# A change to a kernel

A Trainium2 kernel in raw Bass. Each change is traced through the code before it is run; then its result is given, and at the end why.

## The inputs

From the reference program:

~~~python
kernel_name = 'mk_gps_d1_gnn_r8_09e7db'
~~~

The reference program's inputs, by name, type and shape:

~~~text
x: float32 [6250, 512]
src: int32 [100000]
dst: int32 [100000]
L0_gnn_W_src: float32 [512, 512]
L0_gnn_b_src: float32 [512]
L0_gnn_W_dst: float32 [512, 512]
L0_gnn_b_dst: float32 [512]
L0_gnn_W_val: float32 [512, 512]
L0_gnn_b_val: float32 [512]
L0_gnn_attn_l: float32 [8, 64]
L0_gnn_attn_r: float32 [8, 64]
L0_mix_Wq: float32 [512, 512]
L0_mix_Wk: float32 [512, 512]
L0_mix_Wv: float32 [512, 512]
L0_mix_Wo: float32 [512, 512]
L0_mix_omega_q: float32 [64, 64]
L0_mix_omega_k: float32 [64, 64]
L0_ffn_gate_w: float32 [1, 512, 8]
L0_ffn_experts: float32 [8, 512, 512]
~~~

## The kernel

This version passes the check below. Parts that the changes do not touch are left out, as marked.

~~~python
import concourse.bass as bass
from concourse import mybir
from contextlib import ExitStack
FP32 = mybir.dt.float32
INT32 = mybir.dt.int32
BF16 = mybir.dt.bfloat16
ALU = mybir.AluOpType
ACT = mybir.ActivationFunctionType
AX = mybir.AxisListType
N, D = 6250, 512
E = 100000
H, F = 8, 64
P = 125
T = N // P
ET = E // P
KC = D // 128
GT = 2 * P
G = N // GT
C = H // 2
NCH = 16
B = 128
CT = -(-E // (NCH * B))
CL = CT * B
NT = NCH * CT
EQ = NT * B
NE = -(-E // B)
NI = 7
NR = NT // NI
REST = E - (NR - 1) * NI * B
X = 8
CAP = N // X
SLOT = 112
XT = 7
XR = SLOT * XT
ROWS = X * XR
RING = 32
FIRST = 11
AROWS = 4
PAIRS = 8
WPAIRS = 32
BEHIND = 3
LAG = 5
NXI = 6
NXM = 3
LOGLAG = 2
EARLY = 5
R1W, R2W = 26024, 16384
F1 = F + 1
DV = H * F1
NX = XT
AHEAD = 5
XA = X * XT
QN = 4
TS = 10
NOBODY = 1.0e6
TC = 8
TP = ET // TC
HALF = T // 2
TB = 4
NB = -(-CT // TB)
EPS_LN = 1e-5
EPS_PHI = 1e-8
FCLAMP = 50.0
FAR = -1.0e30
BITS = 30
SINK = 8
SCALE = F ** -0.5
def block_tiles(k):
    return sum(c * CT + g < NE for g in range(TB * k, min(TB * k + TB, CT)) for c in range(NCH))
def logits_by(k):
    return sum(block_tiles(j) for j in range(k, NB, 2))
class Steps:
    def __init__(self, eng, sem, passed=None):
        self.passed = passed
        self.eng, self.sem, self.base, self.n, self.i, self.per = eng, sem, 0, 0, 0, 0
    def loop(self, i, per):
        if self.per == 0:
            self.base += self.n
        self.n, self.i, self.per = 0, i, per
    def end(self, trips):
        assert self.n == self.per, (self.n, self.per)
        self.base, self.n, self.i, self.per = self.base + trips * self.per, 0, 0, 0
    def done(self, ins, apart=False):
        self.n += 1
        ins.then_inc(self.sem, 1)
        self.eng.wait_ge(self.sem, self.i * self.per + self.base + self.n)
        if apart:
            self.eng.sem_inc(self.passed, 1)
def trips(eng, n, trip):
    trip(0)
    with eng.Fori(1, n) as i:
        trip(i)
def staggered(eng, ends_of, blocks, stages, steps=None, per=0):
    def step(c, lo, hi):
        for n, f in stages:
            if n == 0:
                if c < T:
                    blocks(c, lo, hi)
            elif n <= c < T + n:
                f(c - n)
    e_ = ends_of(0)
    for c in range(LAG):
        step(c, e_[c], e_[c + 1])
    if steps:
        steps.n -= per * LAG
    with eng.Fori(1, T // LAG) as i:
        if steps:
            steps.loop(i, per * LAG)
        e_ = ends_of(LAG * i)
        for k in range(LAG):
            for n, f in stages:
                if n == 0:
                    blocks(LAG * i + k, e_[k], e_[k + 1])
                else:
                    f(LAG * i + k - n)
    if steps:
        steps.end(T // LAG)
    for c in range(T, T + LAG):
        step(c, None, None)
def rev(a):
    return a[:, ::-1]
def gps_layer(nc, x, srcT, dstT, dst, W_src, b_src, W_dst, b_dst, W_val, b_val, attn_l, attn_r,
              Wq, Wk, Wv, Wo, omega_q, omega_k, gate_w, experts, out):
    ctx = ExitStack()
    with ctx:
        def sb(name, shape, dt=FP32):
            return ctx.enter_context(nc.sbuf_tensor(name, shape, dt))
        def sem(name):
            return ctx.enter_context(nc.semaphore(name))
        def dram(name, shape):
            return nc.dram_tensor(name, shape, FP32, kind="Internal").ap()
        el_tab = dram("el_tab", (N, H))
        er_tab = dram("er_tab", (N, H))
        val_tab = dram("val_tab", (N, DV))
        xm_tab = dram("xm_tab", (N, D))
        er_starts = dram("er_starts", (EQ, H))
        src_nat = dram("src_nat", (EQ,))
        R = sb("R", [128, R1W + R2W])
        R1, R2 = R[:, 0:R1W], R[:, R1W:R1W + R2W]
        xnT_all = R1[:, 0:KC * N].rearrange("p (k n) -> p k n", k=KC)
        scan_d = R1[:, 0:CL]
        scan_x = R1[:, CL:2 * CL]
        scan_m = R1[:, 2 * CL:3 * CL]
        scan_p = R1[:, 3 * CL:4 * CL + 1]
        acc = R1[0:P, 0:AROWS * D].rearrange("p (t n) -> p t n", t=AROWS)
        accd = R1[0:P, 4200:4200 + T * H].rearrange("p (t h) -> p t h", t=T)
        stat = R1[0:P, 4600:4600 + 2 * T].rearrange("p (t n) -> p t n", t=T)
        rcnt = sb("rcnt", [P, T])
        rcnt_ = rcnt[:, :]
        EWLO = R2W - NT * H
        EW = R2[:, EWLO:R2W].rearrange("p (t h) -> p t h", h=H)
        EW2 = R2[:, EWLO:R2W].rearrange("p (u h) -> p u h", h=2 * H)
        WS = [R2[:, 6400 + 2048 * i:8448 + 2048 * i].rearrange("p (k n) -> p k n", k=KC) for i in range(4)]
        w_vg, w_k, w_v, w_q = WS
        w_o = WS[0]
        RLO = R1W + EWLO - RING * DV
        ring = R[:, RLO:RLO + RING * DV].rearrange("p (s n) -> p s n", s=RING)
        assert RLO >= 3 * CL and RLO + FIRST * DV > 4 * CL
        ELP = R2[:, 0:NT * H].rearrange("p (g c h) -> p g c h", c=NCH, h=H)
        ert = R2[:, 8448:8448 + NT * H].rearrange("p (g c h) -> p g c h", c=NCH, h=H)
        tops = rcnt_[0:TP, 0:TC].bitcast(INT32)
        topf, top_hi, top_lo = [rcnt_[0:TP, TC * k:TC * k + TC] for k in (1, 2, 3)]
        p_starts, t_iota = R2[0:TP, 2500:2500 + P + 1], R2[0:TP, 2700:2700 + T]
        past = R2[0:TP, 0:TC * (P + 1)].rearrange("p (c q) -> p c q", c=TC)
        in_p = R2[0:TP, 1010:1010 + TC * P].rearrange("p (c q) -> p c q", c=TC)
        in_t = R2[0:TP, 2050:2050 + TC * T].rearrange("p (c q) -> p c q", c=TC)
        lt_sb = [R2[0:2 * H, 14592 + GT * s_:14592 + GT * s_ + GT] for s_ in range(2)]
        look = R2[0:P, 0:ET * H]
        exp_w = R2[:, 0:X * KC * D].rearrange("p (e k n) -> p e k n", e=X, k=KC)
        s_wsrc = R2[:, 6400:8448].rearrange("p (k n) -> p k n", k=KC)
        s_wdst = R2[:, 8448:10496].rearrange("p (k n) -> p k n", k=KC)
        s_prod = R2[:, 10496:12544].rearrange("p (k n) -> p k n", k=KC)
        s_al = R2[:, 12544:13056]
        s_ar = R2[:, 13056:13568]
        s_bs = R2[:, 13568:14080]
        s_bd = R2[:, 14080:14592]
        src_i = sb("src_i", [128, ET], INT32)
        dst_i = sb("dst_i", [128, NI * B], INT32)
        negdst_ = sb("negdst", [128, ET])
        negdst = negdst_[:, 0:NT]
        src_f = src_i[0:P, :].bitcast(FP32)
        src_turned = dst_i[:, 0:NI * P].bitcast(FP32).rearrange("p (j n) -> p j n", j=NI)
        src_rows = dst_i[0:NR, :].bitcast(FP32)
        src_cols, negdst_cols = [a_.rearrange("p (q i) -> p i q", i=NI) for a_ in (src_i[:, 0:NT], negdst)]
        elr_all = negdst_[0:P, :].rearrange("p (a t h) -> p a t h", a=2, h=H)
        ident = sb("ident", [128, 128])
        ones = sb("ones", [128, 128])
        halves = sb("halves", [128, 128])
        before = sb("before", [128, 128])
        omk = sb("omk", [128, 128])
        omq = sb("omq", [128, 128])
        half2 = sb("half2", [128, 2])
        bval = R2[0:P, 15632:16144]
        welr = R2[:, 16144:16208].rearrange("p (k n) -> p k n", k=KC)
        belr = R2[0:P, 16208:16224]
        gw = sb("gw", [128, KC, X])
        eps = sb("eps", [128, 1])
        kvb = R1[:, 25000:25512].rearrange("p (c n) -> p c n", c=C)
        kob = R1[:, 25512:26024].rearrange("p (c n) -> p c n", c=C)
        blank = R1[:, 25000:25000 + CT * H]
        kvacc = sb("kvacc", [128, 2, 258])
        pairs = sb("pairs", [1, T + 2], INT32)
        def pairs_of(eng_type, c):
            _, v_ = nc.values_load_multi_w_load_instructions(pairs[0:1, bass.ds(c, LAG + 1)], engines=(eng_type,),
                                                             min_val=0, max_val=NE // 2 - 1)
            return v_
        work = sb("work", [128, 6400])
        def wk(a, n):
            return work[:, a:a + n]
        x_in = [wk(1024 * b, 1024).rearrange("p (j n) -> p j n", j=2) for b in range(NXI)]
        ln_st6 = [wk(6144 + 12 * b, 12).rearrange("p (j n) -> p j n", j=2) for b in range(2)]
        ln_mv = [wk(6168 + 4 * b, 4).rearrange("p (j n) -> p j n", j=2) for b in range(2)]
        ln_std = [wk(6176 + 2 * b, 2) for b in range(2)]
        ln_rstd = [wk(6180 + 2 * b, 2) for b in range(2)]
        st6 = wk(4128, 12).rearrange("p (j n) -> p j n", j=2)
        mv = wk(4140, 4).rearrange("p (j n) -> p j n", j=2)
        xT = [wk(1000 * b, 1000).rearrange("p (k n) -> p k n", k=KC) for b in range(2)]
        ts = wk(2000, 1000)
        ts3 = ts.rearrange("p (k n) -> p k n", k=KC)
        ts2 = wk(3000, 1000)
        ts23 = ts2.rearrange("p (k n) -> p k n", k=KC)
        phi = wk(4000, 1024).rearrange("p (j n) -> p j n", j=2)
        vext = wk(5024, 1032).rearrange("p (j c n) -> p j c n", j=2, c=C)
        nk = wk(6056, 16).rearrange("p (j n) -> p j n", j=2)
        vout = R2[0:P, 14592:14592 + 2 * DV].rearrange("p (j n) -> p j n", j=2)
        vout4 = vout.rearrange("p j (h f) -> p j h f", h=H)
        xm = [a_.rearrange("p (j n) -> p j n", j=2) for a_ in (wk(0, 1024), wk(1024, 1024), R2[:, 14850:15874])]
        rq = wk(2048, 1000)
        attnT = [wk(3048 + 1000 * b, 1000).rearrange("p (k n) -> p k n", k=KC) for b in range(2)]
        targets = [work[:, 5048 + 512 * b:5560 + 512 * b].rearrange("p (g c h) -> p g c h", c=NCH, h=H) for b in range(2)]
        negdst_rows = work[0:NR, 4048:4048 + NI * B]
        ends, chunk_of, spread = wk(3700, 4), wk(3704, NCH), wk(3720, 4 * NCH).rearrange("q (k c) -> q k c", k=NCH)
        candv, cfl, last_max, spare = wk(3784, 2 * NCH), wk(3816, 2), wk(3820, NB), wk(5500, TB * B)
        onehot = [wk(2112 + 128 * s, P) for s in range(2)]
        absd = [wk(2368 + 128 * s, P) for s in range(2)]
        iota_f = wk(2912, 2 * P).rearrange("p (b n) -> p b n", b=2)
        one250 = wk(2750, 1)
        zrow = wk(2752, 160)
        thr = wk(3266, 1)
        cmp = wk(3272, NT // 2)
        cnt = wk(3674, 2)
        xmb = wk(0, 4 * D).rearrange("p (j n) -> p j n", j=4)
        xn2b = wk(5500, D)
        stds = wk(6024, 2)
        den = wk(4150, H)
        xT6 = wk(4200, 500)
        xT63 = xT6.rearrange("p (k n) -> p k n", k=KC)
        gK, gA, gB, sel, win, pre, cnt_t, keep = [work[0:P, a_:a_ + T * X]
                                                  for a_ in (5100, 2600, 2200, 3000, 3400, 4000, 4400, 5500)]
        gT, hits = wk(5900, 4 * P), wk(3000, 4 * P)
        found, trial, miss, trialw = wk(4800, 1), wk(4802, 1), wk(4804, 1), wk(4810, P)
        same = omk
        slot_s = sb("slot_s", [P, T], INT32)
        slot_g = sb("slot_g", [P, T], INT32)
        noff = sb("noff", [P, T])
        tb = [sb(f"tb{i}", [P, T]) for i in range(3)]
        sm = sb("sm", [P, 8, X])
        smi = sb("smi", [NCH, 1, 1], INT32)
        xsn = [work[0:SLOT, D * s:D * (s + 1)] for s in range(2)]
        xsT = [work[:, 1024 + 448 * s:1472 + 448 * s] for s in range(2)]
        xs = [R1[0:SLOT, D * q:D * (q + 1)] for q in range(NX)]
        ys = [R1[0:SLOT, D * (NX + q):D * (NX + q + 1)] for q in range(NX)]
        hot_b = R1[0:P, 8192:8192 + T * SLOT].rearrange("p (t b) -> p t b", t=T)
        hot_a = R1[0:P, 14000:14000 + T * QN * XA].rearrange("p (t q a) -> p t q a", t=T, q=QN)
        qty = work[0:P, 1920:1920 + T * QN].rearrange("p (t q) -> p t q", q=QN)
        xst = work[0:SLOT, 2200:2200 + QN * XA]
        xs_tok = work[0:SLOT, 2430:2430 + XA].bitcast(INT32)
        iota_b = work[0:P, 4940:4940 + SLOT]
        ps = ctx.enter_context(nc.psum_tensor("ps", [128, 8, 512], FP32))
        weights = ps[:, 5, :].rearrange("p (s h) -> p s h", h=H)
        weights2 = ps[:, 5, :].rearrange("p (u h) -> p u h", h=2 * H)
        def two(b, rows=128):
            return ps[0:rows, b:b + 2, 0:500]
        def chunk(b, k, lo, n, rows=128):
            return ps[0:rows, b + k // 2, (k % 2) * GT + lo:(k % 2) * GT + lo + n]
        names = """elr_params omega_params xn_ready xnT_ready elr_ready idx_loaded val_params proj_params consts_ready
            row_ready er_zeroed er_ready heads_in el_written pe_passed lt_psum lt_copied ln_var ln_std elr_psum v_psum vg_read lq_psum edge_psum er_started ert_loaded xm_ready wo_psum
            attn_ready sp_passed xm_back x1_ready x1_kept
            block_summed experts_loaded y_ready xs_normed xs_transposed
            pool_step pool_passed tops_loaded node_ready tops_below tops_psum looked_up_a looked_up_b starts_moved edge_rows iota_ready
            weights_kept tile_free vals_ready slots_ready hots_ready onehot_free acc_free welr_ready
            xn_transposed fq_read kt_psum lq_read vg_psum v_copied fk_read fk_psum kt_copied qt_psum
            phi_ready kv_added kv_psum qt_copied fq_psum kvb_ready phiq_ready qkv_psum el_added spread_ready cand_psum fold_psum fold_kept targets_ready seg_t_psum negdst_ready
            f_psum cmp_ready weights_ready weights_psum hi_ready msg_ready onehot_ready xT6_ready
            gate_read gate_psum xn2_ready xn2_transposed col_ready col_psum cnt_ready cnt_psum pre_ready
            pre_psum gA_ready gT_psum xsT_copied y_psum act_step var_ready std_ready kexp_done qexp_done dst_t_copied
            er_t_copied shifted dve_step dve_passed dve_misc""".split()
        S = {n: sem(n) for n in names}
        logits_in = [sem(f"logits_in{q}") for q in range(2)]
        x_loaded = [sem(f"x_loaded{b}") for b in range(NXI)]
        xT_loaded = [sem(f"xT_loaded{b}") for b in range(2)]
        val_written = [sem(f"val_written{j}") for j in range(2)]
        xm_in = [sem(f"xm_in{j}") for j in range(NXM)]
        xm_out = [sem(f"xm_out{j}") for j in range(NXM)]
        gathered = [sem(f"gathered{q}") for q in range(PAIRS)]
        xs_loaded = [sem(f"xs_loaded{q}") for q in range(NX)]
        out_written = [sem(f"out_written{q}") for q in range(NX)]
        def by_tile(tab):
            return tab.rearrange("(p t) n -> p t n", t=T)
        def tile_rows(tab, t):
            return by_tile(tab)[:, bass.ds(t, 1), :].rearrange("p a n -> p (a n)")
        def pair_rows(tab, g):
            return by_tile(tab)[:, bass.ds(2 * g, 2), :]
        def rows(tab, t):
            return tab[bass.ds(t * P, P), :]
        block = ctx.enter_context(nc.Block())
        @block.sync
        def _(sp_):
            eng = sp_
            wv4 = "(k p) n -> p k n"
            def load_x(g):
                if g >= NXI:
                    eng.wait_ge(S["xn_transposed"], g - NXI + 1)
                eng.dma_start(x_in[g % NXI][0:P, :, :], by_tile(x)[:, 2 * g:2 * g + 2, :]).then_inc(x_loaded[g % NXI], 16)
            el_v, er_v = by_tile(el_tab), by_tile(er_tab)
            def store_el(g):
                eng.wait_ge(S["elr_ready"], g + 1)
                eng.dma_start(el_v[:, 2 * g:2 * g + 2, :], elr_all[:, 0, 2 * g:2 * g + 2, :]).then_inc(S["el_written"], 16)
# ... lines 319 to 353 left out
            def load_xT(g, b, used):
                if used is not None:
                    eng.wait_ge(S["v_psum"], used)
                eng.dma_start(xT[b], xnT_all[:, :, bass.ds(g * GT, GT)]).then_inc(xT_loaded[b], 16)
            def store_val(g, b):
                for j in range(2):
                    eng.wait_ge(S["vg_read"], 2 * g + j + 1)
                    eng.dma_start(tile_rows(val_tab, 2 * g + j), vout[:, j, :]).then_inc(val_written[j], 16)
            load_xT(0, 0, None)
            def trip(i):
                load_xT(2 * i + 1, 1, 4 * i)
                store_val(2 * i, 0)
                load_xT(2 * i + 2, 0, 4 * i + 2)
                store_val(2 * i + 1, 1)
            trip(0)
            with nc.allow_non_contiguous_dma(reason="32-byte rows"):
                eng.dma_start(er_starts.rearrange("(p a r) h -> p a (r h)", p=128, a=16),
                              blank.unsqueeze(1).to_broadcast([128, 16, CT * H])).then_inc(S["er_zeroed"], 16)
                eng.wait_ge(S["edge_psum"], 2)
                eng.dma_start(dst_i[0:NR - 1, :], dst[0:E - REST].rearrange("(p n) -> p n", n=NI * B)).then_inc(S["heads_in"], 16)
                eng.dma_start(dst_i[NR - 1:NR, 0:REST], dst[E - REST:E].rearrange("(p n) -> p n", p=1)).then_inc(S["heads_in"], 16)
            eng.wait_ge(S["er_ready"], 1)
            with nc.allow_non_contiguous_dma(reason="32-byte rows"):
                eng.dma_start(er_v, elr_all[:, 1, :, :]).then_inc(S["heads_in"], 16)
            with eng.Fori(1, G // 2) as i:
                trip(i)
            store_val(G - 1, 0)
            eng.wait_ge(S["lq_psum"], G)
            eng.dma_start(w_o, Wo.rearrange(wv4, p=128)).then_inc(S["proj_params"], 16)
            for j in range(2):
                eng.wait_ge(val_written[j], 16 * G)
            eng.wait_ge(S["er_started"], 16 * T + 16)
            eng.dma_start(er_starts[0:NCH, :], sm[0:NCH, 0, :]).then_inc(S["ert_loaded"], 16)
            eng.wait_ge(S["ert_loaded"], 16)
            eng.dma_start(R2[:, 8448:8448 + NT * H], er_starts.rearrange("(p r) h -> p (r h)", p=128)).then_inc(S["ert_loaded"], 16)
            def load_x_again(g, b, u):
                if not isinstance(u, int) or u >= 1:
                    eng.wait_ge(xm_out[b], 16 * u)
                eng.dma_start(xm[b][0:P, :, :], pair_rows(x, g)).then_inc(xm_in[b], 16)
            def trip(i):
                for k in range(2 * NXM):
                    load_x_again(2 * NXM * i + k, k % NXM, 2 * i + k // NXM)
            eng.wait_ge(S["phiq_ready"], G)
            trips(eng, G // (2 * NXM), trip)
            load_x_again(G - 1, 0, G // NXM)
            for b in range(NXM):
                eng.wait_ge(xm_out[b], 16 * len(range(b, G, NXM)))
            eng.wait_ge(S["wo_psum"], 2 * G)
            eng.wait_ge(S["attn_ready"], G)
            def hold(sem_, value):
                eng.wait_ge(sem_, value)
                eng.sem_inc(S["sp_passed"], 1)
            def load_xm(t):
                hold(S["xm_back"], 16 * t)
                eng.dma_start(xmb[0:P, bass.ds(t % 4, 1), :].rearrange("p a n -> p (a n)"), rows(xm_tab, t)).then_inc(S["xm_back"], 16)
            def store_x1(t):
                hold(S["x1_ready"], t + 1)
                hold(S["x1_kept"], 16 * t)
                eng.dma_start(rows(out, t), acc[:, bass.ds(t % AROWS, 1), :].rearrange("p a n -> p (a n)")).then_inc(S["x1_kept"], 16)
            for t in range(4):
                load_xm(t)
            for t in range(3):
                store_x1(t)
            with eng.Fori(4, T) as t:
                hold(S["x1_ready"], t - 3)
                load_xm(t)
                store_x1(t - 1)
            store_x1(T - 1)
            eng.wait_ge(S["block_summed"], T)
            eng.wait_ge(S["acc_free"], T + 2)
            for e_ in range(X):
                eng.dma_start(exp_w[:, e_, :, :], experts[e_].rearrange(wv4, p=128)).then_inc(S["experts_loaded"], 16)
            eng.wait_ge(S["x1_kept"], 16 * T)
            for q in range(NX):
                eng.wait_ge(out_written[q], 16 * X)
        @block.gpsimd
        def _(eng):
            st = Steps(eng, S["pool_step"], S["pool_passed"])
            node, start, nxt = noff[:, :], tb[0][:, :], tb[1][:, :]
            st.done(eng.iota(node, pattern=[[1, T]], base=0, channel_multiplier=T, allow_small_or_imprecise_dtypes=True))
            st.done(eng.iota(p_starts, pattern=[[T, P + 1]], base=0, channel_multiplier=0, allow_small_or_imprecise_dtypes=True))
            st.done(eng.iota(t_iota, pattern=[[1, T]], base=0, channel_multiplier=0, allow_small_or_imprecise_dtypes=True))
            st.done(eng.memset(nxt, float(E)))
            st.done(eng.memset(ones[:, :], 1.0))
            eng.sem_inc(S["node_ready"], 1)
            for t_ in (omk, omq):
                st.done(eng.memset(t_[:, :], 0.0))
            eng.sem_inc(S["consts_ready"], 1)
            for t_ in (ident[:, :], halves[:, :], half2[:, :], before[:, :]):
                st.done(eng.memset(t_, 0.0))
            for t_ in (kvb, kob, kvacc):
                st.done(eng.memset(t_[:, :, :], 0.0))
            st.done(eng.memset(eps[:, :], EPS_LN))
            st.done(eng.affine_select(out=ident[:, :], in_=ident[:, :], compare_op=ALU.not_equal, fill=1.0, base=0,
                                      pattern=[[-1, 128]], channel_multiplier=1))
            st.done(eng.affine_select(out=before[:, :], in_=before[:, :], compare_op=ALU.is_ge, fill=1.0, base=0,
                                      pattern=[[-1, 128]], channel_multiplier=1))
            for r in range(2):
                st.done(eng.memset(halves[F * r:F * r + F, F * r:F * r + F], 1.0))
                st.done(eng.memset(half2[F * r:F * r + F, r:r + 1], 1.0))
            eng.sem_inc(S["consts_ready"], 1)
            eng.wait_ge(S["row_ready"], 1)
            for t in range(T):
                eng.indirect_dma_start(out=look[:, P * t:P * t + P].bitcast(INT32), out_offset=None, in_=dst.rearrange("(a b) -> a b", b=P),
                                       in_offset=bass.IndirectOffsetOnAxis(ap=slot_g[:, t:t + 1], axis=0))\
                    .then_inc(S["looked_up_a" if t < HALF else "looked_up_b"], 16)
            eng.wait_ge(S["row_ready"], 2)
            eng.wait_ge(S["el_written"], 16 * G)
            eng.wait_ge(S["edge_rows"], 6)
            st.done(eng.memset(ELP[:, CT - (NT - NE):CT, NCH - 1, :], 0.0))
            def gather_logits(k):
                if k + 2 < NB:
                    eng.wait_ge(logits_in[k % 2], 16 * logits_by(k + 2))
                for g in range(TB * k, min(TB * k + TB, CT)):
                    for c in range(NCH):
                        t = c * CT + g
                        if t >= NE:
                            continue
                        eng.indirect_dma_start(out=ELP[:, g, c, :], out_offset=None, in_=el_tab[:, :],
                                               in_offset=bass.IndirectOffsetOnAxis(ap=src_i[:, t:t + 1], axis=0)).then_inc(logits_in[k % 2], 16)
            for k in range(NB - 1, NB - 1 - EARLY, -1):
                gather_logits(k)
            eng.wait_ge(S["heads_in"], 80)
            eng.indirect_dma_start(out=sm[0:NCH, 0, :], out_offset=None, in_=er_tab[:, :],
                                   in_offset=bass.IndirectOffsetOnAxis(ap=smi[0:NCH, 0, 0:1], axis=0)).then_inc(S["er_started"], 16)
            eng.wait_ge(S["er_zeroed"], 16)
            eng.wait_ge(S["row_ready"], 3)
            eng.wait_ge(S["er_ready"], 1)
            for t in range(T):
                eng.indirect_dma_start(out=er_starts[:, :], out_offset=bass.IndirectOffsetOnAxis(ap=slot_s[:, t:t + 1], axis=0),
                                       in_=elr_all[:, 1, t, :], in_offset=None,
                                       bounds_check=EQ - 1, oob_is_err=False).then_inc(S["er_started"], 16)
            for k in range(NB - 1 - EARLY, -1, -1):
                gather_logits(k)
            eng.wait_ge(S["xm_ready"], 2 * G)
            eng.wait_ge(S["wo_psum"], 2 * G)
            eng.wait_ge(S["er_t_copied"], NB)
            st.done(eng.iota(iota_f.rearrange("p b n -> p (b n)"), pattern=[[1, 2 * P]], base=0, channel_multiplier=0, allow_small_or_imprecise_dtypes=True))
            st.done(eng.memset(one250[:, :], float(2 * P)))
            st.done(eng.memset(zrow[:, :], 0.0))
            st.done(eng.iota(thr[:, :], pattern=[[0, 1]], base=P, channel_multiplier=P, allow_small_or_imprecise_dtypes=True))
            st.done(eng.iota(iota_b, pattern=[[1, SLOT]], base=0, channel_multiplier=0, allow_small_or_imprecise_dtypes=True))
            st.done(eng.iota(sm[:, 4, :], pattern=[[XR, X]], base=0, channel_multiplier=0, allow_small_or_imprecise_dtypes=True))
            st.done(eng.iota(noff[:, :], pattern=[[P, T]], base=ROWS, channel_multiplier=1, allow_small_or_imprecise_dtypes=True))
            eng.sem_inc(S["iota_ready"], 1)
            for j in range(2):
                eng.wait_ge(val_written[j], 16 * G)
            eng.wait_ge(S["seg_t_psum"], 3 * NB)
            def gather_pair(u):
                for s in range(2):
                    slot = (2 * u + s + FIRST) % RING
                    if 2 * u + s < RING and slot < FIRST:
                        eng.wait_ge(S["shifted"], min((RLO + slot * DV + DV - 1 - 3 * CL) // (TB * B) + 2, NB))
                    eng.indirect_dma_start(out=ring[:, slot, :], out_offset=None, in_=val_tab[:, :],
                                           in_offset=bass.IndirectOffsetOnAxis(ap=src_i[:, 2 * u + s:2 * u + s + 1], axis=0))\
                        .then_inc(gathered[u % PAIRS], 16)
            def report(u):
                eng.wait_ge(gathered[u % PAIRS], 32 * (u // PAIRS + 1))
                eng.sem_inc(S["vals_ready"], 2)
            for u in range(NE // 2):
                eng.wait_ge(S["tile_free"], 2 * u + 2)
                gather_pair(u)
                if u >= BEHIND:
                    report(u - BEHIND)
            for u in range(NE // 2 - BEHIND, NE // 2):
                report(u)
            eng.wait_ge(S["x1_kept"], 16 * T)
            eng.wait_ge(S["slots_ready"], 1)
            def read_rows(n):
                q, r = n % NX, n // NX
                if r:
                    eng.wait_ge(out_written[q], 16 * r)
                eng.indirect_dma_start(out=xs[q], out_offset=None, in_=out[:, :],
                                       in_offset=bass.IndirectOffsetOnAxis(ap=xs_tok[:, n:n + 1], axis=0),
                                       bounds_check=N - 1, oob_is_err=False).then_inc(xs_loaded[q], 16)
            for n in range(AHEAD):
                read_rows(n)
            for n in range(XA):
                q = n % NX
                eng.wait_ge(S["y_ready"], n + 1)
                eng.indirect_dma_start(out=out[:, :], out_offset=bass.IndirectOffsetOnAxis(ap=xs_tok[:, n:n + 1], axis=0),
                                       in_=ys[q], in_offset=None,
                                       bounds_check=N - 1, oob_is_err=False).then_inc(out_written[q], 16)
                if n + AHEAD < XA:
                    read_rows(n + AHEAD)
        @block.tensor
        def _(pe):
            pe.sem_inc(S["tile_free"], RING - 1)
            pe.sem_inc(S["onehot_free"], 2)
            pe.sem_inc(S["acc_free"], 2)
            def mm(o, l, r, start=True, stop=True):
                return pe.matmul(o, l, r, start=start, stop=stop)
            pe.wait_ge(S["node_ready"], 1)
            pe.wait_ge(S["tops_below"], 1)
            for c in range(TC):
                mm(ps[0:P, 7, 0:T], past[:, c, 0:P], ones[0:TP, 0:T], c == 0, False)
                last = mm(ps[0:P, 7, 0:T], in_p[:, c, :], in_t[:, c, :], False, c == TC - 1)
            last.then_inc(S["tops_psum"], 1)
            pe.wait_ge(S["consts_ready"], 2)
            pe.wait_ge(S["edge_rows"], 1)
            for j in range(NI):
                n_ = min(128, ET - 128 * j)
                last = pe.transpose(ps[0:n_, 4 + j // 4, (j % 4) * P:(j % 4) * P + P], src_f[:, 128 * j:128 * j + n_], ident[0:P, 0:P])
            last.then_inc(S["edge_psum"], 1)
            def turn_rows(rows_, b):
                for i in range(NI):
                    last = pe.transpose(ps[:, b + i // 4, (i % 4) * NR:(i % 4) * NR + NR], rows_[:, B * i:B * i + B], ident[0:NR, 0:NR])
                last.then_inc(S["edge_psum"], 1)
            def turn(g, s):
                if not isinstance(g, int) or g >= 2:
                    pe.wait_ge(S["xnT_ready"], g - 1)
                for j in range(2):
                    pe.wait_ge(S["xn_ready"], 2 * g + j + 1)
                    for k in range(KC):
                        last = pe.transpose(chunk(2 * (s % 2), k, j * P, P), x_in[s][0:P, j, 128 * k:128 * k + 128], ident[0:P, 0:P])
                last.then_inc(S["xn_transposed"], 1)
            def logits(g, s):
                pe.wait_ge(S["xnT_ready"], g + 1)
                if not isinstance(g, int) or g >= 2:
                    pe.wait_ge(S["lt_copied"], g - 1)
                if isinstance(g, int) and g == 0:
                    pe.wait_ge(S["welr_ready"], 1)
                for k in range(KC):
                    last = mm(ps[0:2 * H, 4 + s, 0:GT], welr[:, k, :], xnT_all[:, k, bass.ds(g * GT, GT)], k == 0, k == KC - 1)
                last.then_inc(S["lt_psum"], 1)
            def turn_back(g, s):
                pe.wait_ge(S["lt_copied"], g + 1)
                if not isinstance(g, int) or g >= 2:
                    pe.wait_ge(S["elr_ready"], g - 1)
                if isinstance(g, int) and g == 0:
                    pe.wait_ge(S["edge_rows"], 6)
                pe.sem_inc(S["pe_passed"], 1)
                for j in range(2):
                    last = pe.transpose(ps[0:P, 6 + s, 16 * j:16 * j + 16], lt_sb[s][:, j * P:j * P + P], ident[0:2 * H, 0:2 * H])
                last.then_inc(S["elr_psum"], 1)
# ... lines 589 to 622 left out
                def values(j):
                    pe.wait_ge(S["vg_read"], 2 * g + j)
                    for k in range(KC):
                        last = mm(ps[0:P, 2, :], xT[b][:, k, j * P:j * P + P], w_vg[:, k, :], k == 0, k == KC - 1)
                    last.then_inc(S["vg_psum"], 1)
                    pe.wait_ge(S["v_copied"], 2 * g + j)
                    for k in range(KC):
                        last = mm(ps[0:P, 3, :], xT[b][:, k, j * P:j * P + P], w_v[:, k, :], k == 0, k == KC - 1)
                    last.then_inc(S["v_psum"], 1)
                def scores_k(j):
                    pe.wait_ge(S["fk_read"], 4 * g + 2 * j)
                    for c in range(C):
                        mm(ps[0:P, 4, 128 * c:128 * c + 128], ts3[:, c, j * P:j * P + P], omk[:, :])
                        last = mm(ps[0:P, 7, 2 * c:2 * c + 2], ts23[:, c, j * P:j * P + P], half2[:, :])
                    last.then_inc(S["fk_psum"], 1)
# ... lines 638 to 662 left out
            def trip(i):
                group(2 * i, 0, i)
                group(2 * i + 1, 1, i)
# ... lines 666 to 675 left out
            def sums_of_keys(g, b):
                if not isinstance(g, int) or g >= 2:
                    pe.wait_ge(S["attn_ready"], g - 1)
                for c in range(C):
                    last = mm(chunk(2 * b, c, 0, GT), kob[:, c, :], xnT_all[:, c, bass.ds(g * GT, GT)])
                last.then_inc(S["qkv_psum"], 1)
            def output(g, b):
                pe.wait_ge(S["attn_ready"], g + 1)
                if not isinstance(g, int) or g >= 2:
                    pe.wait_ge(S["xm_ready"], 2 * g - 2)
                for j in range(2):
                    for c in range(C):
                        last = mm(ps[0:P, 4 + 2 * b + j, :], attnT[b][:, c, j * P:j * P + P], w_o[:, c, :], c == 0, c == C - 1)
                    last.then_inc(S["wo_psum"], 1)
# ... lines 690 to 694 left out
            def trip(i):
                sums_of_keys(2 * i + 1, 1)
                output(2 * i, 0)
                sums_of_keys(2 * i + 2, 0)
                output(2 * i + 1, 1)
# ... lines 700 to 702 left out
            def turn_block(tab_, k, b, first=0):
                for g in range(TB * k, min(TB * k + TB, CT)):
                    last = pe.transpose(ps[:, b, (g % TB) * B:(g % TB) * B + B], tab_[:, g - first, :, :].rearrange("p c h -> p (c h)"),
                                        ident[:, :])
                last.then_inc(S["seg_t_psum"], 1)
# ... lines 708 to 747 left out
                def tiles(u, lastone):
                    for s in range(2):
                        pe.wait_ge(S["msg_ready"], 2 * u + s + 1)
                        pe.wait_ge(S["onehot_ready"], 2 * (u + c) + s + 1)
                        stop = lastone and s == 1
                        row = ring[:, bass.ds((2 * u + s + FIRST) % RING, 1), :].rearrange("p a n -> p (a n)")
                        m = mm(halves_of[0], onehot[s], row[:, 0:DV // 2], False, stop)
                        if not lastone:
                            m.then_inc(S["tile_free"], 1)
                        mm(halves_of[1], onehot[s], row[:, DV // 2:DV], False, stop).then_inc(S["onehot_free"], 1)
# ... lines 758 to 761 left out
            def gates(t):
                pe.wait_ge(S["xT6_ready"], t + 1)
                pe.wait_ge(S["gate_read"], t)
                for k in range(KC):
                    last = mm(ps[0:P, 6, 0:X], xT63[:, k, :], gw[:, k, :], k == 0, k == KC - 1)
                last.then_inc(S["gate_psum"], 1)
            def turn_xn2(t):
                pe.wait_ge(S["xn2_ready"], t + 1)
                pe.wait_ge(S["xT6_ready"], t)
                for k in range(KC):
                    last = pe.transpose(ps[:, 4, k * P:k * P + P], xn2b[0:P, 128 * k:128 * k + 128], ident[0:P, 0:P])
                last.then_inc(S["xn2_transposed"], 1)
            staggered(pe, lambda c: pairs_of(mybir.EngineType.PE, c), block_sums, ((0, None), (4, gates), (3, turn_xn2)))
            def trip(i):
                pe.wait_ge(S["col_ready"], i + 1)
                mm(ps[0:P, 0, 0:X], ones[0:P, 0:P], sm[:, 0, :]).then_inc(S["col_psum"], 1)
# ... lines 778 to 800 left out
            def turn_xs(n, s):
                pe.wait_ge(S["xs_normed"], n + 1)
                pe.wait_ge(S["xsT_copied"], max(n - 1, 0) if isinstance(n, int) else n - 1)
                for k in range(KC):
                    last = pe.transpose(ps[:, 4 + s, k * SLOT:k * SLOT + SLOT], xsn[s][:, 128 * k:128 * k + 128], ident[0:SLOT, 0:SLOT])
                last.then_inc(S["xs_transposed"], 1)
            def product(n, s, e_):
                pe.wait_ge(S["xsT_copied"], n + 1)
                pe.wait_ge(S["y_ready"], max(n - 1, 0) if isinstance(n, int) else n - 1)
                for k in range(KC):
                    last = mm(ps[0:SLOT, 6 + s, :], xsT[s][:, k * SLOT:k * SLOT + SLOT],
                              exp_w[:, bass.ds(e_, 1), k, :].rearrange("p a n -> p (a n)"), k == 0, k == KC - 1)
                last.then_inc(S["y_psum"], 1)
            def trip(i, final=False):
                for m in range(2 * XT):
                    if not (final and m == 2 * XT - 1):
                        turn_xs(i * 2 * XT + m + 1, (m + 1) % 2)
                    product(i * 2 * XT + m, m % 2, 2 * i + m // XT)
# ... lines 819 to 841 left out
            def deviation(g, s):
                act.wait_ge(S["ln_var"], g + 1)
                fn(ln_std[s][0:P, :], ln_mv[s][0:P, :, 1], ACT.Sqrt, bias=eps[0:P, :]).then_inc(S["ln_std"], 1)
            def copy_xT(g, s):
                act.wait_ge(S["xn_transposed"], g + 1)
                fn(xnT_all[:, :, bass.ds(g * GT, GT)].rearrange("p (b q) n -> p b q n", q=2),
                   two(2 * s).rearrange("p b (q n) -> p b q n", q=2), ACT.Copy).then_inc(S["xnT_ready"], 1)
            def copy_lt(g, s):
                act.wait_ge(S["lt_psum"], g + 1)
                if not isinstance(g, int) or g >= 2:
                    act.wait_ge(S["elr_psum"], g - 1)
                fn(lt_sb[s], ps[0:2 * H, 4 + s, 0:GT], ACT.Copy).then_inc(S["lt_copied"], 1)
            def copy_logits(g, s):
                act.wait_ge(S["elr_psum"], g + 1)
                fn(elr_all[:, :, bass.ds(2 * g, 2), :], ps[0:P, 6 + s, 0:32].rearrange("p (j a h) -> p a j h", j=2, a=2), ACT.Copy)\
                    .then_inc(S["elr_ready"], 1)
            def trip(i):
                for b in range(NXI):
                    g = NXI * i + b
                    deviation(g + 1, (b + 1) % 2)
                    copy_xT(g, b % 2)
                    if not isinstance(g, int) or g >= 1:
                        copy_lt(g - 1, (b - 1) % 2)
                    if not isinstance(g, int) or g >= 2:
                        copy_logits(g - 2, b % 2)
# ... lines 867 to 881 left out
                def v_copy(j):
                    act.wait_ge(S["v_psum"], 2 * g + j + 1)
                    act.wait_ge(S["kv_psum"], g)
                    fn(vext[0:P, j, :, 0:128], ps[0:P, 3, :].rearrange("p (c n) -> p c n", c=C), ACT.Copy).then_inc(S["v_copied"], 1)
# ... lines 886 to 899 left out
            def trip(g):
                group(g)
# ... lines 902 to 907 left out
            def spread_targets(k):
                n = min(TB, CT - TB * k)
                fn(targets[k % 2][:, 0:n, :, :], by_block[:, TB * k:TB * k + n, :].unsqueeze(3).to_broadcast([128, n, NCH, H]), ACT.Copy)\
                    .then_inc(S["targets_ready"], 1)
# ... lines 912 to 914 left out
            def store_xm(g, b):
                act.wait_ge(S["xm_ready"], 2 * g + 2)
                act.dma_start(pair_rows(xm_tab, g), xm[b][0:P, :, :]).then_inc(xm_out[b], 16)
            def trip(i):
                for k in range(2 * NXM):
                    store_xm(2 * NXM * i + k, k % NXM)
# ... lines 921 to 933 left out
            def keep_weights(k):
                act.wait_ge(S["weights_psum"], k + 1)
                n = min(TB, CT - TB * k)
                fn(ew_v[:, TB * k:TB * k + n, :, :], ps[:, 6 + k % 2, 0:n * 128].rearrange("p (g c h) -> p g c h", g=n, c=NCH), ACT.Copy)                    .then_inc(S["weights_kept"], 1)
# ... lines 938 to 946 left out
            def row_of(c):
                return iota_f[:, bass.ds(c % 2, 1), :].rearrange("p a n -> p (a n)")
            def onehots(u, c, shifts):
                if not isinstance(u, int):
                    act.wait_ge(S["onehot_ready"], 2 * (u + c))
                fn(absd[0], row_of(c), ACT.Abs, bias=negdst[:, bass.ds(2 * u, 1)])
                fn(absd[1], row_of(c), ACT.Abs, bias=negdst[:, bass.ds(2 * u + 1, 1)]).then_inc(S["act_step"], 1)
                act.wait_ge(S["act_step"], (u + c) + 1 + shifts)
                for s in range(2):
                    act.wait_ge(S["onehot_free"], 2 * (u + c) + s + 1)
                    fn(onehot[s], absd[s], ACT.Relu, scale=-1.0, bias=1.0).then_inc(S["onehot_ready"], 1)
            def copy_xn2(t):
                act.wait_ge(S["xn2_transposed"], t + 1)
                act.wait_ge(S["gate_psum"], t)
                fn(xT6, ps[:, 4, 0:500], ACT.Copy).then_inc(S["xT6_ready"], 1)
            def block_onehots(c, lo, hi):
                with act.If(lo < hi):
                    with act.Fori(lo, hi) as u:
                        onehots(u + 1, c, c)
                if not isinstance(c, int) or c >= 4:
                    copy_xn2(c - 4)
                if not isinstance(c, int) or c < T - 1:
                    act.wait_ge(S["act_step"], (hi + c) + 1 + c)
                    onehots(hi, c + 1, c)
# ... lines 971 to 981 left out
            def deviation2(t):
                act.wait_ge(S["var_ready"], t + 1)
                fn(stds[0:P, bass.ds(t % 2, 1)], stat[:, bass.ds(t, 1), 1:2].rearrange("p a n -> p (a n)"), ACT.Sqrt, bias=eps[0:P, :])\
                    .then_inc(S["std_ready"], 1)
            onehots(0, 0, 0)
            def last_xn2(c):
                if isinstance(c, int) and c >= T - 4:
                    copy_xn2(c)
            def onehots_and_sums(c, lo, hi):
                block_onehots(c, lo, hi)
                copy_sums(c, hi)
            staggered(act, lambda c: pairs_of(mybir.EngineType.Activation, c), onehots_and_sums, ((0, None), (2, deviation2), (4, last_xn2)))
            def trip(i):
                for s in range(2):
                    n = 2 * i + s
                    act.wait_ge(S["xs_transposed"], n + 1)
                    act.wait_ge(S["y_psum"], max(n - 1, 0) if isinstance(n, int) else n - 1)
                    fn(xsT[s], ps[:, 4 + s, 0:KC * SLOT], ACT.Copy).then_inc(S["xsT_copied"], 1)
# ... lines 1000 to 1021 left out
            def first_edge(lo, hi, sem_):
                v.wait_ge(sem_, 16 * (hi - lo))
                n_ = hi - lo
                l3 = look[:, P * lo:P * hi].rearrange("p (t n) -> p t n", n=P)
                i3 = look[:, P * lo:P * hi].bitcast(INT32).rearrange("p (t n) -> p t n", n=P)
                st.done(v.tensor_tensor(out=l3, in0=i3, in1=node[:, lo:hi].unsqueeze(2).to_broadcast([P, n_, P]), op=ALU.is_lt))
                st.done(v.tensor_reduce(out=tmp[:, lo:hi], in_=l3, axis=AX.X, op=ALU.add))
            def all_edges():
                st.done(v.scalar_tensor_tensor(out=start, in0=start, scalar=float(P), in1=tmp, op0=ALU.mult, op1=ALU.add))
                v.sem_inc(S["row_ready"], 1)
# ... lines 1032 to 1043 left out
            def stats(g, b, u):
                v.wait_ge(x_loaded[b % NXI], 16 * (u + 1))
                for j in range(2):
                    st.done(v.bn_stats(out=ln_st6[b % 2][0:P, j, :], in_=x_in[b % NXI][0:P, j, :]), apart=True)
                    last = v.bn_aggr(out=ln_mv[b % 2][0:P, j, :], in_=ln_st6[b % 2][0:P, j, :])
                last.then_inc(S["ln_var"], 1)
            def norm(g, b):
                s_ = b % 2
                v.wait_ge(S["ln_std"], g + 1)
                st.done(v.reciprocal(ln_rstd[s_][0:P, :], ln_std[s_][0:P, :]))
                for j in range(2):
                    x_ = x_in[b][0:P, j, :]
                    v.tensor_scalar(x_, x_, ln_mv[s_][0:P, j, 0:1], ln_rstd[s_][0:P, j:j + 1], ALU.subtract, ALU.mult)\
                        .then_inc(S["xn_ready"], 1)
            def fold_logit_weights():
                v.wait_ge(S["elr_params"], 96)
                for w_, a_, o_ in ((s_wsrc, s_al, 0), (s_wdst, s_ar, H)):
                    st.done(v.tensor_tensor(out=s_prod, in0=w_, in1=a_.unsqueeze(1).to_broadcast([128, KC, D]), op=ALU.mult))
                    st.done(v.tensor_reduce(out=welr[:, :, o_:o_ + H], in_=s_prod.rearrange("p k (h f) -> p k h f", h=H), axis=AX.X, op=ALU.add))
                for b_, a_, o_ in ((s_bs, s_al, 0), (s_bd, s_ar, H)):
                    st.done(v.tensor_tensor(out=b_, in0=b_, in1=a_, op=ALU.mult))
                    st.done(v.tensor_reduce(out=belr[:, o_:o_ + H], in_=b_[0:P, :].rearrange("p (h f) -> p h f", h=H), axis=AX.X, op=ALU.add))
                st.done(v.tensor_tensor(out=belr[:, 0:H], in0=belr[:, 0:H], in1=belr[:, H:2 * H], op=ALU.add))
                v.sem_inc(S["welr_ready"], 1)
            def add_bias():
                v.wait_ge(S["elr_ready"], G)
                er_ = elr_all[:, 1, :, :]
                v.tensor_tensor(out=er_, in0=er_, in1=belr[:, 0:H].unsqueeze(1).to_broadcast([P, T, H]), op=ALU.add).then_inc(S["er_ready"], 1)
# ... lines 1072 to 1083 left out
            def keep_rows(out_, bank, lo, n, rows_=128):
                v.tensor_copy(out_, ps[0:rows_, bank, lo:lo + n].rearrange("p (j n) -> p j n", j=out_.shape[1])).then_inc(S["edge_rows"], 1)
# ... lines 1086 to 1113 left out
                def values(j):
                    v.wait_ge(S["vg_psum"], 2 * g + j + 1)
                    v.wait_ge(val_written[j], 16 * g)
                    v.tensor_tensor(out=vout4[:, j, :, 0:F], in0=ps[0:P, 2, :].rearrange("p (h f) -> p h f", h=H),
                                    in1=bval.rearrange("p (h f) -> p h f", h=H), op=ALU.add).then_inc(S["vg_read"], 1)
# ... lines 1119 to 1148 left out
                    v.tensor_copy(kob[h_, c, h_], kv4[h_, c, 128:129].to_broadcast([F, F])).then_inc(S["dve_misc"], 1)
# ... lines 1150 to 1160 left out
            def divide(g, b):
                v.wait_ge(S["qkv_psum"], g + 1)
                if not isinstance(g, int) or g >= 1:
                    v.wait_ge(S["attn_ready"], g)
                st.done(v.reciprocal(rq.rearrange("p (b n) -> p b n", b=2), two(2 * b)))
                if not isinstance(g, int) or g >= 2:
                    v.wait_ge(S["wo_psum"], 2 * g - 2)
                v.tensor_tensor(out=attnT[b], in0=xnT_all[:, :, bass.ds(g * GT, GT)], in1=rq.rearrange("p (k n) -> p k n", k=KC), op=ALU.mult)\
                    .then_inc(S["attn_ready"], 1)
            def add_x(g, b, q, u):
                v.wait_ge(xm_in[q], 16 * (u + 1))
                for j in range(2):
                    v.wait_ge(S["wo_psum"], 2 * g + j + 1)
                    v.tensor_tensor(out=xm[q][0:P, j, :], in0=xm[q][0:P, j, :], in1=ps[0:P, 4 + 2 * b + j, :], op=ALU.add).then_inc(S["xm_ready"], 1)
            def trip(i):
                if not isinstance(i, int):
                    st.loop(i, 2 * NXM)
                for k in range(2 * NXM):
                    g = 2 * NXM * i + k
                    divide(g + 1, (k + 1) % 2)
                    add_x(g, k % 2, k % NXM, 2 * i + k // NXM)
# ... lines 1182 to 1208 left out
            def columns(k):
                return TB * k * B, min(TB * k * B + TB * B, CL)
# ... lines 1211 to 1240 left out
            v.tensor_copy(pairs[0:1, 1:T + 1], ps[0:1, 5, 0:T]).then_inc(S["dve_misc"], 1)
# ... lines 1242 to 1251 left out
            def move_weights(u):
                v.tensor_copy(weights2[:, bass.ds(u % WPAIRS, 1), :].rearrange("p a h -> p (a h)"),
                              EW2[:, bass.ds(u, 1), :].rearrange("p a h -> p (a h)")).then_inc(S["weights_kept"], 1)
            def messages(u):
                v.wait_ge(S["vals_ready"], 2 * u + 1)
                move_weights(u + 1)
                v.wait_ge(S["weights_kept"], NB + u + 1)
                for s in range(2):
                    v.wait_ge(S["vals_ready"], 2 * u + s + 1)
                    r3 = ring[:, bass.ds((2 * u + s + FIRST) % RING, 1), :].rearrange("p a (h f) -> p (a h) f", h=H)
                    w_ = weights[:, bass.ds((2 * u + s) % (2 * WPAIRS), 1), :].rearrange("p a h -> p (a h)").unsqueeze(2).to_broadcast([128, H, F1])
                    v.tensor_tensor(out=r3, in0=r3, in1=w_, op=ALU.mult).then_inc(S["msg_ready"], 1)
            def block_messages(c, lo, hi):
                with v.If(lo < hi):
                    with v.Fori(lo, hi) as u:
                        messages(u + 1)
            def read_gates(t):
                v.wait_ge(S["gate_psum"], t + 1)
                v.tensor_scalar(gK[:, bass.ds(t * X, X)], ps[0:P, 6, 0:X], 1e-10, None, ALU.max).then_inc(S["gate_read"], 1)
            def slot_of(t):
                return xmb[0:P, bass.ds(t % 4, 1), :].rearrange("p a n -> p (a n)")
            def x1_row(t):
                return acc[:, bass.ds(t % AROWS, 1), :].rearrange("p a n -> p (a n)")
            def stat_of(t, lo, hi):
                return stat[:, bass.ds(t, 1), lo:hi].rearrange("p a n -> p (a n)")
            def norm_x1(t):
                v.wait_ge(S["std_ready"], t + 1)
                st.done(v.reciprocal(stat_of(t, 1, 2), stds[0:P, bass.ds(t % 2, 1)]))
                v.wait_ge(S["xn2_transposed"], t)
                v.tensor_scalar(xn2b[0:P, :], x1_row(t), stat_of(t, 0, 1), stat_of(t, 1, 2), ALU.subtract, ALU.mult)\
                    .then_inc(S["xn2_ready"], 1)
# ... lines 1283 to 1301 left out
            def te(a_):
                return a_.rearrange("p (t e) -> p t e", e=X)
            def et(a_):
                return a_.rearrange("p (t e) -> p e t", e=X)
            def over_t(a_):
                return a_.unsqueeze(1).to_broadcast([P, T, X])
            def over_e(a_):
                return a_.unsqueeze(2).to_broadcast([P, T, X])
# ... lines 1310 to 1314 left out
            def trip(i):
                st.loop(i, 6)
                st.done(v.tensor_tensor(out=te(gB), in0=te(gK), in1=over_e(sa[:, :]), op=ALU.mult))
                st.done(v.tensor_reduce(out=sm[:, 0, :], in_=et(gB), axis=AX.X, op=ALU.add))
                v.sem_inc(S["col_ready"], 1)
                v.wait_ge(S["col_psum"], i + 1)
                st.done(v.reciprocal(sm[:, 2, :], ps[0:P, 0, 0:X]))
                st.done(v.tensor_tensor(out=te(gB), in0=te(gK), in1=over_t(sm[:, 2, :]), op=ALU.mult))
                st.done(v.tensor_reduce(out=sr[:, :], in_=te(gB), axis=AX.X, op=ALU.add))
                st.done(v.reciprocal(sa[:, :], sr[:, :]))
# ... lines 1325 to 1333 left out
            v.tensor_copy(gT[:, 0:3 * P], ps[:, 1, 0:3 * P]).then_inc(S["dve_misc"], 1)
            v.tensor_copy(gT[0:tail, 3 * P:4 * P], ps[0:tail, 1, 3 * P:4 * P]).then_inc(S["dve_misc"], 1)
# ... lines 1336 to 1356 left out
            def rank(r):
                v.sem_inc(S["pre_ready"], 1)
                v.wait_ge(S["pre_psum"], r + 1)
                ct3 = cnt_t.rearrange("p (e t) -> p e t", e=X)
                st.done(v.tensor_copy(ct3, et(ps[0:P, 3, 0:T * X])))
                st.done(v.tensor_tensor_scan(out=gB, data0=keep, data1=cnt_t, initial=0.0, op0=ALU.mult, op1=ALU.add))
                st.done(v.tensor_tensor(out=gB, in0=gB, in1=cnt_t, op=ALU.subtract))
                st.done(v.tensor_tensor(out=te(pre), in0=te(ps[0:P, 2, 0:T * X]), in1=gB.rearrange("p (e t) -> p t e", e=X), op=ALU.add))
# ... lines 1365 to 1406 left out
            def of_slot(q, n):
                return xst[:, bass.ds(XA * q + n, 1)]
            def norm_xs(n, m, r):
                v.wait_ge(xs_loaded[m % NX], 16 * (r + 1))
                if not isinstance(n, int) or n >= 2:
                    v.wait_ge(S["xs_transposed"], n - 1)
                x_ = xs[m % NX]
                v.tensor_scalar(xsn[m % 2], x_, of_slot(0, n), of_slot(1, n), ALU.subtract, ALU.mult).then_inc(S["xs_normed"], 1)
            def finish(n, m):
                x_ = xs[m % NX]
                v.wait_ge(S["y_psum"], n + 1)
                v.scalar_tensor_tensor(out=ys[m % NX], in0=ps[0:SLOT, 6 + m % 2, :], scalar=of_slot(2, n), in1=x_,
                                       op0=ALU.mult, op1=ALU.add).then_inc(S["y_ready"], 1)
            def trip(i, final=False):
                for m in range(2 * XT):
                    n = 2 * XT * i + m
                    if not (final and m + 2 >= 2 * XT):
                        norm_xs(n + 2, m + 2, 2 * i + (m + 2) // XT)
                    finish(n, m)
# ... lines 1426 to 1431 left out
_INS = ["x", "srcT", "dstT", "dst", "L0_gnn_W_src", "L0_gnn_b_src", "L0_gnn_W_dst", "L0_gnn_b_dst", "L0_gnn_W_val", "L0_gnn_b_val",
        "L0_gnn_attn_l", "L0_gnn_attn_r", "L0_mix_Wq", "L0_mix_Wk", "L0_mix_Wv", "L0_mix_Wo", "L0_mix_omega_q", "L0_mix_omega_k",
        "L0_ffn_gate_w", "L0_ffn_experts"]
def kernel(**inputs):
# ... lines 1436 to 1444 left out
    for name in _INS:
        a = _np.ascontiguousarray(laid[name])
        arrays[f"in_{name}_dram"] = a
        args.append(nc.dram_tensor(f"in_{name}_dram", a.shape, _mybir.dt.from_np(a.dtype), kind="ExternalInput").ap())
    args.append(nc.dram_tensor("out_0_dram", (N, D), _mybir.dt.float32, kind="ExternalOutput").ap())
# ... lines 1450 to 1453 left out
~~~

## The check

Each version is built for the chip and then run in the instruction-level simulator with its race detector on. The run must end, and the outputs must be finite and agree with the reference within bounds. A version can fail by a data race, a semaphore race, a deadlock, NaN or inf, wrong values, a read of memory that it has not written, or a refusal by the build. The simulator fills memory that was never written with NaN and refuses most reads of bytes that still belong to an earlier tile.

## Change 1, to the kernel above

~~~diff
--- before.py
+++ after.py
@@ -198,6 +198,7 @@
         kvb = R1[:, 25000:25512].rearrange("p (c n) -> p c n", c=C)
         kob = R1[:, 25512:26024].rearrange("p (c n) -> p c n", c=C)
         blank = R1[:, 25000:25000 + CT * H]
+        pacer = R1[:, 25600:25920]
         kvacc = sb("kvacc", [128, 2, 258])
         pairs = sb("pairs", [1, T + 2], INT32)
         def pairs_of(eng_type, c):
@@ -461,6 +462,10 @@
             eng.wait_ge(S["el_written"], 16 * G)
             eng.wait_ge(S["edge_rows"], 6)
             st.done(eng.memset(ELP[:, CT - (NT - NE):CT, NCH - 1, :], 0.0))
+            def pace(area):
+                eng.wait_ge(S["pool_step"], st.n)
+                eng.memset(area, 0.0).then_inc(S["pool_step"], 1)
+                st.n += 1
             def gather_logits(k):
                 if k + 2 < NB:
                     eng.wait_ge(logits_in[k % 2], 16 * logits_by(k + 2))
@@ -471,6 +476,7 @@
                             continue
                         eng.indirect_dma_start(out=ELP[:, g, c, :], out_offset=None, in_=el_tab[:, :],
                                                in_offset=bass.IndirectOffsetOnAxis(ap=src_i[:, t:t + 1], axis=0)).then_inc(logits_in[k % 2], 16)
+                        pace(pacer)
             for k in range(NB - 1, NB - 1 - EARLY, -1):
                 gather_logits(k)
             eng.wait_ge(S["heads_in"], 80)
~~~

### Trace

1. The diff, hunk by hunk.
 - Hunk 1 adds `pacer = R1[:, 25600:25920]`, a 320-column fp32 view of R1. No new allocation.
 - Hunk 2 adds `pace(area)` on gpsimd: a wait on `pool_step`, a memset of `area` to 0.0, an increment of `pool_step`, and `st.n += 1`.
 - Hunk 3 calls `pace(pacer)` after each logits gather, in every block k of `gather_logits`.

2. Sizes. xnT_all takes KC*N columns of R1; with P = 125 and `kvb` starting at column 25000, N = 6250 fits exactly, so T = 50 and G = 25. CT = ceil(100000/2048) = 49, NT = 784, NE = 782, NB = 13. The early call covers k = 12 down to 8: 15 + 63 + 3*64 = 270 tiles. The later call covers k = 7 down to 0: 512 tiles. So there are 782 paces.

3. Is the operand legal? It is an SBUF fp32 memset on gpsimd over 128 partitions, with columns 25600 to 25919 inside R1W = 26024. Legal, and no space is added.

4. Does the counter stay sound? `Steps.done` waits for `i*per + base + n`. On this engine base and i are 0, so st.n is the number of increments so far. The first pace waits for that number, which the preceding `st.done(eng.memset(ELP...` already reached. Each pace adds one increment and one to st.n, so the next wait names exactly the earlier increments. The last pace is followed, among others, by `st.done(eng.iota(iota_f...`, whose wait value includes it. Every printed increment of `pool_step` comes from Pool. No deadlock or ambiguous wait appears here.

5. Which names own columns 25600 to 25919?
 - `blank` ends at 25000 + 49*8 = 25392: clear.
 - `kvb` ends at 25512: clear.
 - `kob = R1[:, 25512:26024]` contains the whole pacer. In kob columns it is 88 to 407: the end of c = 0, all of c = 1 and 2, and the first 24 columns of c = 3.
 - `scan_p` ends at 4*6272 + 1 = 25089: clear.
 - `ring` starts at RLO = 26024 + 10112 - 16640 = 19496 and crosses pacer, but Pool itself issues those gathers later, after the `xm_ready` wait and the st.done waits that cover the paces. Closed.

6. Who uses kob, and when? Pool zeroes it at the start, before `consts_ready`. The vector engine then fills it: `v.tensor_copy(kob[h_, c, h_], kv4[h_, c, 128:129].to_broadcast([F, F])).then_inc(S["dve_misc"], 1)`. The tensor engine reads it in `sums_of_keys`: `mm(chunk(2 * b, c, 0, GT), kob[:, c, :], ...)`. For c = 1, both halves of the copy fall inside pacer.

7. Does anything order all 782 paces before that copy? The key phase that precedes it is fed by `load_xT`, `store_val`, `vg_psum`, `v_psum` and `kv_psum`. None of the printed waits in that chain names `pool_step` or `logits_in`. On Pool, the second half of the gathers waits for `heads_in`, `er_zeroed`, `row_ready`, `er_ready` and older `logits_in`, nothing that pins it before the end of the key phase. Lines 1119 to 1148, just ahead of the copy, are left out, so a wait there cannot be read. Even a wait on the gathers' `logits_in` would not cover the last pace: its memset is issued after the last gather and increments only `pool_step`.

8. Does the reverse order hold, with paces after the tensor engine's reads? Pool reaches `eng.wait_ge(S["xm_ready"], 2 * G)` only after the last `gather_logits`. No wait on `kob`'s writer or reader precedes the paces. The engines run independently unless a semaphore joins them, as the Trainium skill's architecture page states. So a Pool memset and the vector copy are unordered, and so are the memset and the matmul reads.

9. Is it also a value fault? A pace landing after the copy zeroes normalising columns. `divide` then takes the reciprocal of sums that can be zero, so inf or wrong values could follow. That depends on timing, whereas the missing order does not. The original memset of kob was safe because it sat before `consts_ready`; these memsets have no such signal.

10. Remaining places. Pace does not touch ELP or src_i, so the gathers keep their data. The repeated memsets of one area are serialised by the `pool_step` wait. Nothing else closes or fails here.

11. Weighing. The unordered write of kob's columns by Pool against the vector copy and the matmul reads is met on any schedule as a missing order. Wrong or infinite values come second, since they need the unlucky timing. The forecast is a data race on `kob` in R1; the only reservation is the left-out lines before the copy.

Verdict before the run: it fails with a data race (chance of passing: 5 in 100).

### Result

The version failed with a data race.

~~~text
RaceCondition: Single-core race (core 0)
WRITE(R) without proper synchronization with prior op WRITE(R) which is Pool instruction #1590, but this WRITE is only synchronized with Pool instructions through #26.
Prior Instruction I-4491 :  PL Memset wait:S[pool_step]>=752 out=[dt.float32@R_set+25600:[[42408, 128], [1, 320]]] mode=Const constant=0  update:S[pool_step]++1
Current Instruction I-15103 : DVE TensorCopy out=[dt.float32@R_set+25640:[[42408, 64], [1, 64]]] in=[dt.float32@kvacc_set+257:[[516, 64], [0, 64]]]  update:S[dve_misc]++1
~~~

## Trying a fix

Step 7 found this fault. Memset I-4491 writes `R` columns 25600 to 25919; DVE copy I-15103 fills `kob` from 25640 (25512 + 128, c = 1), synchronized with Pool only through #26, not pace #1590. `pacer` needs idle columns: `work` 6080 to 6399.

~~~diff
--- before.py
+++ after.py
@@ -199,5 +199,4 @@
         kob = R1[:, 25512:26024].rearrange("p (c n) -> p c n", c=C)
         blank = R1[:, 25000:25000 + CT * H]
-        pacer = R1[:, 25600:25920]
         kvacc = sb("kvacc", [128, 2, 258])
         pairs = sb("pairs", [1, T + 2], INT32)
@@ -214,4 +213,5 @@
         ln_std = [wk(6176 + 2 * b, 2) for b in range(2)]
         ln_rstd = [wk(6180 + 2 * b, 2) for b in range(2)]
+        pacer = wk(6080, 320)
         st6 = wk(4128, 12).rearrange("p (j n) -> p j n", j=2)
         mv = wk(4140, 4).rearrange("p (j n) -> p j n", j=2)
~~~

The `el_written` wait puts the last uses of `x_in[5]` and the `ln_` views before the first pace. `nk` and `targets[1]` end at 6072, and `gT` likely follows `vals_ready`, which Pool raises after the paces are waited for. Width, count and space total stay the same. The main risk is a left-out line that uses these columns of `work` during the gathers; the printed views show none, so a pass is likely. Chance of passing: 88 in 100.

The patched version passed the check.

The run confirms that the paces raise no report once the pacer is off `kob`; the patched version was not run on a chip. The patch cures the fault: all 782 paces keep their width and `pool_step` order, and no wait is added. Nothing of the change is given up. That `gT` follows `vals_ready` is a guess at left-out lines. The printed lines show no other place to mend. The number 1590 in the try counts Pool's instructions, not paces: the memset that waits for 752 is the 731st of the 782 paces, since 22 increments precede the first.

## Why change 1 failed

The pacer lies over `kob`, and no semaphore orders the paces before the vector engine's copy: the message has that copy synchronized with Pool only through instruction #26. Engines are ordered only by semaphores, as the Trainium skill's architecture page has it. A write by one engine into columns that another fills and reads needs a signal between them.

Before the change, Pool's only write of `kob` ahead of the copy was the early memset, which is waited for before `consts_ready` is raised the second time.

A chip could be harmed too: a late memset would zero columns that `sums_of_keys` reads (not run).

The trace in hindsight. The forecast was right. Step 5 decided it by laying the pacer over `kob`. Steps 6 and 7 then named the copy, c = 1 included, and the missing order.

Step 7 could not read the lines just ahead of the copy; the message settles that doubt.

Step 9's second fault, zeroed normalising columns, is not run. The patched version does not have it, because its pacer no longer meets `kob`.

To carry over. When a change makes one engine write a slice of a shared buffer, list every view over those columns, and for each view, used before, during or after that period, find what orders the new write with its writes and reads.
